# Per-expert weight scales and tables moved from VectorE and ScalarE to GpSimd, with matching reordering of the Gram matmuls and ScalarE steps

A Trainium2 kernel in raw Bass, reviewed for correctness before it was run.

## The reference

~~~python
import numpy as np
import jax
import jax.numpy as jnp
def _softmax(x, axis=-1):
    return jax.nn.softmax(x, axis=axis)
def _gelu(x):
    return jax.nn.gelu(x, approximate=True)
def _silu(x):
    return jax.nn.silu(x)
def _sigmoid(x):
    return jax.nn.sigmoid(x)
def _layernorm(x, axis=-1, eps=1e-05):
    m = jnp.mean(x, axis=axis, keepdims=True)
    v = jnp.var(x, axis=axis, keepdims=True)
    return (x - m) / jnp.sqrt(v + eps)
def _scatter_add(tgt, idx, src, axis=0):
    return tgt.at[idx].add(src)
def _segment_sum(src, seg, n):
    return jax.ops.segment_sum(src, seg, n)
kernel_name = 'mk_sandwich_d1_jaxref_r4_80e32a'
def setup_inputs(seed: int=0):
    np.random.seed(seed)
    _w = jnp.asarray
    def _L0_attn_setup():
        import jax, jax.numpy as jnp
        import numpy as np
        EPS = 1e-06
        def _l2_norm(t):
            inv = 1.0 / jnp.linalg.norm(t, ord=2, axis=-2)
            return t * inv[:, None, :]
        key = jax.random.key(seed)
        ks = jax.random.split(key, 8)
        B, C, D = (16, 512, 256)
        s = 1.0 / np.sqrt(D)
        return {'x': jax.random.normal(ks[0], (B, C, D), dtype=jnp.float32), 'Wq': jax.random.normal(ks[1], (D, D), dtype=jnp.float32) * s, 'bq': jnp.zeros((D,), dtype=jnp.float32), 'Wk': jax.random.normal(ks[2], (D, D), dtype=jnp.float32) * s, 'bk': jnp.zeros((D,), dtype=jnp.float32), 'Wv': jax.random.normal(ks[3], (D, D), dtype=jnp.float32) * s, 'bv': jnp.zeros((D,), dtype=jnp.float32), 'gamma': jax.random.normal(ks[4], (1,), dtype=jnp.float32) * 0.1}
    _L0_attn_in = _L0_attn_setup()
    def _L0_ffn_setup():
        import jax, jax.numpy as jnp
        import numpy as np
        B, S, D, E, H, DO = (4, 512, 256, 8, 1024, 256)
        TOP_K = 2
        LN_EPS = 1e-05
        key = jax.random.key(seed)
        ks = jax.random.split(key, 9)
        s = 0.02
        return {'x': jax.random.normal(ks[0], (B, S, D), dtype=jnp.float32), 'W1': jax.random.normal(ks[1], (E, D, H), dtype=jnp.float32) * s, 'b1': jnp.zeros((E, H), dtype=jnp.float32), 'W2': jax.random.normal(ks[2], (E, H, DO), dtype=jnp.float32) * s, 'b2': jnp.zeros((E, DO), dtype=jnp.float32), 'gate_W': jax.random.normal(ks[3], (D, E), dtype=jnp.float32) * s, 'shared_W': jax.random.normal(ks[4], (D, DO), dtype=jnp.float32) * s, 'shared_b': jnp.zeros((DO,), dtype=jnp.float32), 'gamma': jnp.ones((DO,), dtype=jnp.float32), 'beta': jnp.zeros((DO,), dtype=jnp.float32)}
    _L0_ffn_in = _L0_ffn_setup()
    _d = {'L0_attn_x': _L0_attn_in['x'], 'L0_attn_Wq': _L0_attn_in['Wq'], 'L0_attn_bq': _L0_attn_in['bq'], 'L0_attn_Wk': _L0_attn_in['Wk'], 'L0_attn_bk': _L0_attn_in['bk'], 'L0_attn_Wv': _L0_attn_in['Wv'], 'L0_attn_bv': _L0_attn_in['bv'], 'L0_attn_gamma': _L0_attn_in['gamma'], 'L0_ffn_W1': _L0_ffn_in['W1'], 'L0_ffn_b1': _L0_ffn_in['b1'], 'L0_ffn_W2': _L0_ffn_in['W2'], 'L0_ffn_b2': _L0_ffn_in['b2'], 'L0_ffn_gate_W': _L0_ffn_in['gate_W'], 'L0_ffn_shared_W': _L0_ffn_in['shared_W'], 'L0_ffn_shared_b': _L0_ffn_in['shared_b'], 'L0_ffn_gamma': _L0_ffn_in['gamma'], 'L0_ffn_beta': _L0_ffn_in['beta']}
    _x0 = _d['L0_attn_x']
    _d['L0_attn_x'] = jax.random.normal(jax.random.fold_in(jax.random.key(seed), 1), (8, 512, 256), dtype=_x0.dtype)
    del _x0
    return _d
def reference(L0_attn_x, L0_attn_Wq, L0_attn_bq, L0_attn_Wk, L0_attn_bk, L0_attn_Wv, L0_attn_bv, L0_attn_gamma, L0_ffn_W1, L0_ffn_b1, L0_ffn_W2, L0_ffn_b2, L0_ffn_gate_W, L0_ffn_shared_W, L0_ffn_shared_b, L0_ffn_gamma, L0_ffn_beta):
    def _L0_attn_ref(x, Wq, bq, Wk, bk, Wv, bv, gamma):
        import jax, jax.numpy as jnp
        import numpy as np
        EPS = 1e-06
        def _l2_norm(t):
            inv = 1.0 / jnp.linalg.norm(t, ord=2, axis=-2)
            return t * inv[:, None, :]
        B, C, L = x.shape
        Q = x @ Wq.T + bq
        K = x @ Wk.T + bk
        V = x @ Wv.T + bv
        Q = jnp.transpose(_l2_norm(Q), (0, 2, 1))
        K = _l2_norm(K)
        tailor_sum = 1.0 / (L + jnp.einsum('bnc,bc->bn', Q, jnp.sum(K, axis=-1) + EPS))
        value_sum = jnp.sum(V, axis=-1)[:, :, None]
        matrix = jnp.einsum('bmn,bcn->bmc', K, V)
        matrix_sum = value_sum + jnp.einsum('bnm,bmc->bcn', Q, matrix)
        weight_value = matrix_sum * tailor_sum[:, None, :]
        return x + gamma * weight_value
    def _L0_ffn_ref(x, W1, b1, W2, b2, gate_W, shared_W, shared_b, gamma, beta):
        import jax, jax.numpy as jnp
        import numpy as np
        B, S, D, E, H, DO = (4, 512, 256, 8, 1024, 256)
        TOP_K = 2
        LN_EPS = 1e-05
        d = x.shape[-1]
        flat = x.reshape(-1, d)
        n_exp = gate_W.shape[-1]
        probs = jax.nn.softmax(flat @ gate_W, axis=-1)
        topk_w, topk_idx = jax.lax.top_k(probs, TOP_K)
        topk_w = topk_w / topk_w.sum(axis=-1, keepdims=True)
        combine = (jax.nn.one_hot(topk_idx, n_exp, dtype=flat.dtype) * topk_w[..., None]).sum(axis=1)
        out = 0.5 * jax.nn.gelu(flat @ shared_W + shared_b, approximate=False)
        for e in range(n_exp):
            h = jax.nn.gelu(flat @ W1[e] + b1[e], approximate=False)
            out = out + combine[:, e:e + 1] * (h @ W2[e] + b2[e])
        mean = out.mean(axis=-1, keepdims=True)
        var = ((out - mean) ** 2).mean(axis=-1, keepdims=True)
        out = (out - mean) * jax.lax.rsqrt(var + LN_EPS) * gamma + beta
        return out.reshape(*x.shape[:-1], out.shape[-1])
    x = L0_attn_x
    x = x + _layernorm(_L0_attn_ref(_layernorm(x, axis=-1), L0_attn_Wq, L0_attn_bq, L0_attn_Wk, L0_attn_bk, L0_attn_Wv, L0_attn_bv, L0_attn_gamma), axis=-1)
    x = x + _layernorm(_L0_ffn_ref(_layernorm(x, axis=-1), L0_ffn_W1, L0_ffn_b1, L0_ffn_W2, L0_ffn_b2, L0_ffn_gate_W, L0_ffn_shared_W, L0_ffn_shared_b, L0_ffn_gamma, L0_ffn_beta), axis=-1)
    return x
_drawn_inputs = setup_inputs
def setup_inputs(seed=0):
    import zlib
    import numpy as np
    out = dict(_drawn_inputs(seed))
    spreads = {'L0_attn_bq': (0.0, 2.0),
     'L0_attn_bk': (0.0, 2.0),
     'L0_attn_bv': (0.0, 2.0),
     'L0_ffn_b1': (0.0, 0.1),
     'L0_ffn_b2': (0.0, 0.1),
     'L0_ffn_shared_b': (0.0, 0.1),
     'L0_ffn_gamma': (1.0, 0.2),
     'L0_ffn_beta': (0.0, 0.1)}
    factors = {'L0_attn_Wq': 34.271, 'L0_attn_Wk': 33.859, 'L0_attn_Wv': 36.575}
    for name, (base, spread) in spreads.items():
        noise = np.random.default_rng([zlib.crc32(name.encode()), seed]).standard_normal(out[name].shape)
        drawn = base * np.exp(spread * noise) if base else spread * noise
        out[name] = jnp.asarray(drawn.astype(out[name].dtype))
    for name, factor in factors.items():
        out[name] = (out[name] * factor).astype(out[name].dtype)
    return out
~~~

## The kernel before

This version passed the check below.

Parts that the change does not touch are left out, as marked.

~~~python
from contextlib import ExitStack
import concourse.bass as bass
from concourse import mybir
from concourse.alu_op_type import AluOpType as ALU
ACT = mybir.ActivationFunctionType
AX = mybir.AxisListType
F32 = mybir.dt.float32
F16 = mybir.dt.float16
I32 = mybir.dt.int32
P = 128
EPS_LN = 1e-5
EPS_TAILOR = 1e-6
SX = 2048.0
TOP = 32768.0
ROUTE = 496
PICKS, PLACES = 11, 14
KAPPA = 0.0625
NORMS, TAILOR = 3, 3
SETUP_V = 14
LOW_ROW = 32
EV_BOUNDS, EV = 4, 9
EXP_MASK = 0x7F800000
EXP_FLIP = float(0x7F000000)
BT = 256
HALVES = BT // P
FIRST = 5
ROWS = 6
INNER_GROUPS = ((0, 8), (8, 16), (16, 20), (20, 24), (24, 28), (28, 30), (30, 32))
OUTER_GROUPS = ((0, 8), (8, 12), (12, 20), (20, 24), (24, 28), (28, 30), (30, 32))
def sandwich(nc, x_in, Wq, bq, Wk, bk, Wv, bv, gam, W1, b1, W2, b2, gate_W, shared_W, shared_b, lng, lnb, out):
    B, C, D = x_in.shape
    E, _, H = W1.shape
    T = C // P
    NF = D // P
    NH = H // P
    TOK = B * C
    NG = TOK // P
    UNITS = 2 * TOK // P + E - 1
    NB = -(-UNITS // HALVES)
    PAIRS = 2 * TOK
    RB = TOK // BT
    SLOTS = E * TOK + (HALVES * NB - 2 * TOK // P) * P
    PAD_COLS = SLOTS // P
    KEPT = 7
    LENT = 4
    EARLY = -(-(2 * C * FIRST - E * (BT - 1)) // BT)
    LATER = NB - EARLY
    JOINT = E // HALVES
    SPOTS = HALVES * JOINT + LATER - JOINT
    SITES = EARLY + SPOTS
    RING = B // 2
    SEGS = (B - FIRST + 2) * E
    WE = 2 * NF * H + 2 * NH * D
    DE = D + E
    TURN = list(range(KEPT, E)) + list(range(KEPT))
    AWAY = E - KEPT
    SECOND = (1, 3, 5)
    def dram(name, shape, dt):
        return nc.dram_tensor(name, shape, dt).ap()
# ... lines 60 to 65 left out
    with ctx:
        def sb(name, shape, dt):
            return ctx.enter_context(nc.sbuf_tensor(name, shape, dt))
        def sem(name):
            return ctx.enter_context(nc.semaphore(name))
        W = sb("W", [P, E * WE], F16)
        X = sb("X", [P, NG, D], F32)
# ... lines 73 to 104 left out
        ssq = sb("ssq", [P, 4], F32)
        bnd = sb("bnd", [P, 4], F32)
        scl = sb("scl", [P, 4], F32)
        inv = sb("inv", [P, 4], F32)
        der = sb("der", [P, 4], F32)
        essq = sb("essq", [P, 4], F32)
        ebnd = sb("ebnd", [P, 4], F32)
        escl = sb("escl", [P, 4], F32)
        einv = sb("einv", [P, 4], F32)
        tab = sb("tab", [P, 3, E], F32)
        slot_i = sb("slot_i", [P, B, 2, T], I32)[:, :, :, :]
        pay = sb("pay", [P, B, T, 2, 4], I32)[:, :, :, :, :]
        ej_i = sb("ej_i", [P, SITES], I32)
        tb = sb("tb", [P, ROWS, HALVES, 4], I32)
        gone = sb("gone", [P, E], F32)[:, :]
        lean = sb("lean", [P, 2, HALVES], F32)
        class Carver:
            def __init__(self, pools):
                self.pools = [list(p) for p in pools]
# ... lines 124 to 228 left out
        banks = ctx.enter_context(nc.psum_tensor("banks", [P, 8 * 512], F32))
        PS = [banks[:, i * 512:(i + 1) * 512] for i in range(8)]
        GRAM_PS, TURN_PS, SMALL_PS, COS_PS = PS[0], PS[1], PS[2], PS[5]
        AWQ_PS = PS[3].rearrange("p (f d) -> p f d", f=NF)
        AWK_PS = PS[4].rearrange("p (f d) -> p f d", f=NF)
        MIX_PS = banks[:, 3 * 512:5 * 512].rearrange("p (f n) -> p f n", f=NF)
        Z_PS = banks[:, 6 * 512:8 * 512].rearrange("p (t d) -> p t d", t=T)
        SHARED_PS = [PS[0], PS[1]]
        NORM_AT, EXPERT_AT = 0, 8
# ... lines 238 to 347 left out
        b1_ready = sem("b1_ready")
        shared_low = sem("shared_low")
        awk_ps = sem("awk_ps")
        awq_ps = sem("awq_ps")
        norms_ready = sem("norms_ready")
        xf_ready = sem("xf_ready")
        gap_ready = sem("gap_ready")
        share_ready = sem("share_ready")
        expert_steps = sem("expert_steps")
        expert_roots = sem("expert_roots")
        setup_roots = sem("setup_roots")
        shared_high = sem("shared_high")
        enter_dev = sem("enter_dev")
        enter_factor = sem("enter_factor")
        gq_ready = sem("gq_ready")
        z_dev = sem("z_dev")
        z_factor = sem("z_factor")
        z_shift = sem("z_shift")
        x1_dev = sem("x1_dev")
        x1_factor = sem("x1_factor")
        passed = sem("passed")
# ... lines 369 to 377 left out
        last_mean = sem("last_mean")
        def past(count):
            return max(count, 0) if isinstance(count, int) else count
        def settle(eng):
            eng.sem_inc(passed, 1)
        def chain(eng, name, start):
            count = [0]
            def link(ins):
                count[0] += 1
                ins.then_inc(name, 1)
                eng.wait_ge(name, start + count[0])
            link.count = count
            return link
# ... lines 391 to 420 left out
        LATE_PS = PS[7]
# ... lines 422 to 462 left out
        LEAVE = (1, 0, 3, 2)
# ... lines 464 to 475 left out
        def _(sp):
# ... lines 477 to 481 left out
            def load_w1(i):
                if i == 1:
                    sp.wait_ge(table_init, 16)
                sp.wait_ge(w1_high, freed(i))
                sp.wait_ge(w1_low, freed(i))
                sp.dma_start(staged(i, 0), W1[TURN[i]].rearrange("(f p) n -> p f n", p=P)).then_inc(w1_in[room_of(i)], 16)
            def load_w2(i):
                if i == 1:
                    sp.wait_ge(table_init, 16)
                sp.wait_ge(w2_high, freed(i))
                sp.wait_ge(w2_low, freed(i))
                sp.dma_start(staged(i, 1), W2[TURN[i]].rearrange("(j p) n -> p j n", p=P)).then_inc(w2_in[room_of(i)], 16)
            def put_away(i):
                sp.wait_ge(w1_low, i + 1)
                sp.wait_ge(w2_low, i + 1)
                sp.wait_ge(w1_high, i + 1)
                sp.wait_ge(w2_high, i + 1)
# ... lines 499 to 622 left out
        def _(g):
            g.memset(eps[:, 0:1], EPS_LN / SX / SX).then_inc(consts_set, 1)
            g.memset(eps[:, 2:3], EPS_LN).then_inc(consts_set, 1)
            g.memset(eps[:, 3:4], -0.5).then_inc(consts_set, 1)
            g.memset(ident32, 0.0).then_inc(identity_set, 1)
            g.memset(ones32[:, :], 1.0).then_inc(consts_set, 1)
# ... lines 629 to 636 left out
            g.memset(ones16[:, :], 1.0).then_inc(units_set, 1)
            g.memset(sides, SX).then_inc(units_set, 1)
            g.memset(srow, 0.0).then_inc(units_set, 1)
            g.wait_ge(wide_set, 1)
# ... lines 641 to 670 left out
            def place(b):
# ... lines 672 to 682 left out
                    settle(g)
                    link(g.tensor_copy(slot_i[:, b, k, :], slot_f))
                settle(g)
                for k in range(2):
                    link(g.tensor_scalar(pay[:, b, :, k, 2].bitcast(F32), gap[b % 2], der[:, 1:2], k - 0.5, ALU.mult, ALU.mult))
                assert link.count[0] == PLACES
            def keep_places(b):
                g.wait_ge(placed, PLACES * (b + 1))
                g.tensor_copy(place_then[:, b - FIRST + 1, :], place_of).then_inc(first_placed, 1)
            def write_slots(b, t):
                for k in range(2):
                    g.indirect_dma_start(out=table, out_offset=bass.IndirectOffsetOnAxis(ap=slot_i[:, b, k, t:t + 1], axis=0),
                                         in_=pay[:, b, t, k, :], in_offset=None).then_inc(table_first if b < FIRST else table_rest, 16)
            def gather(j):
                g.wait_ge(rows_in[j % ROWS], rows_landed(j))
                if j == 0:
                    g.wait_ge(xf_stored, 16 * FIRST)
                if j == EARLY:
                    g.wait_ge(xf_stored, 16 * B)
# ... lines 702 to 708 left out
                if j < NB - 1:
                    g.wait_ge(y_ready, HALVES * (j + 1))
                    settle(g)
                for h in range(HALVES):
                    if j == NB - 1:
                        g.wait_ge(y_ready, HALVES * j + h + 1)
                        settle(g)
                    g.indirect_dma_start(out=y_rows, out_offset=bass.IndirectOffsetOnAxis(ap=tb[:, j % ROWS, h, 1:2], axis=0),
                                         in_=y32[:, j % 2 * HALVES + h, :], in_offset=None).then_inc(y_stored[j % 2], 16)
            g.wait_ge(table_init, 16)
            for b in range(B - 2):
                if b + 3 == B:
                    g.wait_ge(cosines_ps, B)
                    gather(0)
                    gather(1)
                place(b)
                if b >= FIRST - 1:
                    keep_places(b)
                g.wait_ge(placed, PLACES * (b + 1))
                settle(g)
                write_slots(b, 0)
                g.wait_ge(mix_ps, b + 3)
                write_slots(b, 1)
                g.wait_ge(z_ps, b + 3)
                write_slots(b, 2)
# ... lines 734 to 752 left out
            def inner_factors(n):
# ... lines 754 to 757 left out
                g.wait_ge(tail_factor, 3 * n + 1)
                g.tensor_tensor(cft[0][:, lo:hi], cft[0][:, lo:hi], eps[:, 3:4].broadcast_to([P, hi - lo]), ALU.pow).then_inc(tail_factor, 1)
                g.wait_ge(tail_factor, 3 * n + 2)
                g.tensor_tensor(shift_i[:, lo:hi], mvt[0][:, lo:hi, 0], cft[0][:, lo:hi], ALU.mult).then_inc(tail_factor, 1)
                g.wait_ge(tail_factor, 3 * n + 3)
                g.tensor_scalar(shift_i[:, lo:hi], shift_i[:, lo:hi], -1.0, None, ALU.mult).then_inc(tail_shift, 1)
            def outer_factors(n):
# ... lines 765 to 768 left out
                g.wait_ge(last_factor, 3 * n + 1)
                g.tensor_tensor(cft[1][:, lo:hi], cft[1][:, lo:hi], eps[:, 3:4].broadcast_to([P, hi - lo]), ALU.pow).then_inc(last_factor, 1)
                g.wait_ge(last_factor, 3 * n + 2)
                g.tensor_tensor(shift_o[:, lo:hi], mvt[1][:, lo:hi, 0], cft[1][:, lo:hi], ALU.mult).then_inc(last_factor, 1)
# ... lines 773 to 824 left out
        @block.tensor
        def _(pe):
            pe.wait_ge(identity_set, 2)
            pe.wait_ge(wqk_shifted, 1)
            for f in range(NF):
                for j in range(2 * NF):
                    mm = pe.transpose(MIX_PS[:, f, j * P:(j + 1) * P], wqk_n[:, (j + NF) % (2 * NF), f * P:(f + 1) * P], ident32)
            mm.then_inc(wqk_turned, 1)
            pe.wait_ge(consts_set, 6)
            def grams(b):
                pe.wait_ge(xs_ready, T * (b + 1))
                pe.wait_ge(gram_ready, b)
                pe.wait_ge(u_ready, past(T * (b - 2)))
                pe.wait_ge(counts_ready, past(b - 2))
                for i in range(NF):
                    for t in range(T):
                        mm = pe.matmul(GRAM_PS[:, i * D:(i + 1) * D], xs[:, t, i * P:(i + 1) * P], xs[:, t, :], start=(t == 0), stop=(t == T - 1))
                mm.then_inc(gram_ps, 1)
            def turn_x(b, f):
                pe.wait_ge(xs_ready, T * (b + 1))
                pe.wait_ge(xT_ready, NF * b + f)
                if f == 0:
                    pe.wait_ge(u_ready, past(T * (b - 2) + 3))
                for t in range(T):
                    mm = pe.transpose(TURN_PS[:, t * P:(t + 1) * P], xs[:, t, f * P:(f + 1) * P], ident32)
                mm.then_inc(x_turned, 1)
            def weigh(b):
# ... lines 852 to 863 left out
            def key_norms(b):
                pe.wait_ge(prod_ready, b + 1)
                pe.wait_ge(norms_ready, 2 * b)
                pe.wait_ge(totals_ready, min(b, E - 1))
                for c in range(NF):
                    for l in range(NF):
# ... lines 870 to 932 left out
            def totals(i):
# ... lines 934 to 936 left out
                pe.matmul(SMALL_PS[:, EXPERT_AT:EXPERT_AT + 3], ones32[:, :], essq[:, 0:3], start=True, stop=True).then_inc(totals_ps, 1)
            def count(b):
                if b + 2 < B:
                    pe.wait_ge(u_ready, T * (b + 1))
# ... lines 941 to 962 left out
            def step(s):
                entering, mixing, leaving, placing, i = tokens(s + 1), tokens(s), tokens(s - 1), tokens(s - 2), expert(s)
                if mixing is not None:
                    weigh(mixing)
                if placing is not None:
                    count(placing)
                if mixing is not None:
                    key_norms(mixing)
                    cosines(mixing)
                if i is not None:
                    totals(i)
                if entering is not None:
                    grams(entering)
                if mixing is not None:
                    mix(mixing)
                if leaving is not None:
                    turn_xf(leaving, 0)
                    turn_xf(leaving, 1)
                    for n in range(3):
                        shared(leaving, n)
                if mixing is not None:
                    turn_mix(mixing)
# ... lines 985 to 1026 left out
            last_step()
            pe.wait_ge(w1_low, E)
            pe.wait_ge(blocks_ready, 1)
            pe.wait_ge(u_ready, T * (B - 1))
            pe.wait_ge(norms_ready, 2 * B)
            pe.wait_ge(totals_ready, E)
            pe.wait_ge(counts_ready, B - 2)
            mine = {}
# ... lines 1035 to 1090 left out
            turn(2)
            pe.wait_ge(w2_low, E)
            down(0, 0)
            turn_xf(B - 1, 0)
# ... lines 1095 to 1120 left out
        def _(a):
            a.wait_ge(consts_set, 6)
            a.preload_act_table(ACT.Sqrt)
            def spread(which, name, need, epsc, scale):
                a.wait_ge(need[0], need[1])
                settle(a)
                a.activation(sd[:, which, :], mv[:, which, :, 1], ACT.Sqrt, bias=eps[:, epsc:epsc + 1], scale=scale).then_inc(name, 1)
            def gram_out(b):
                a.wait_ge(gram_ps, b + 1)
                a.wait_ge(awk_ps, b)
                settle(a)
# ... lines 1132 to 1150 left out
            def norms(b):
                a.wait_ge(norms_ps, b + 1)
                a.wait_ge(norm_steps, NORMS * b)
                settle(a)
                a.activation(kn[:, NF:2 * NF], SMALL_PS[:, NORM_AT:NORM_AT + NF], ACT.Sqrt).then_inc(norms_ready, 1)
            def q_roots(b):
                a.wait_ge(q_norms, NF * (b + 1))
                settle(a)
                a.activation(kn[:, 0:NF], qnorm[:, :], ACT.Sqrt).then_inc(norms_ready, 1)
            def cosines_out(b):
                a.wait_ge(cosines_ps, b + 1)
# ... lines 1162 to 1164 left out
                for l in range(NF):
                    a.activation(gk[:, l, :], COS_PS[:, l * D:(l + 1) * D], ACT.Copy, scale=rk[:, NF + l:NF + l + 1]).then_inc(cosines_ready, 1)
            def mix_scale(b):
                a.wait_ge(mixed, NF * (b + 1))
                a.wait_ge(tailor_steps, TAILOR * (b + 1))
                settle(a)
                for n in range(NF):
                    a.activation(ymix[:, n, :], ymix[:, n, :], ACT.Copy, scale=dn[:, n:n + 1]).then_inc(mix_scaled, 1)
            def xf_high(b):
                a.wait_ge(xf_ready, T * (b + 1))
# ... lines 1175 to 1183 left out
            def shared_out(b, n):
# ... lines 1185 to 1188 left out
                settle(a)
                a.activation(u[:, t, :], shared_bank(b, t)[:, 0:DE], ACT.Copy, scale=der[:, 0:1]).then_inc(u_ready, 1)
            def totals_out(i):
                a.wait_ge(totals_ps, i + 1)
                a.wait_ge(expert_steps, EV * i)
                settle(a)
                a.activation(etot, SMALL_PS[:, EXPERT_AT:EXPERT_AT + 3], ACT.Copy).then_inc(totals_ready, 1)
            def counts_out(b):
                a.wait_ge(counts_ps, b + 1)
# ... lines 1198 to 1200 left out
            def w2_square(i):
                a.wait_ge(w2_in[room_of(i)], landed(i))
                a.wait_ge(totals_ps, i)
                if slot(i) == KEPT - 2:
                    a.wait_ge(w2_low, i)
                if i >= AWAY and LENT <= slot(i) < LENT + AWAY:
                    a.wait_ge(put[slot(i) - LENT], 16)
                settle(a)
                a.activation(w2_part(slot(i), 0), staged(i, 1), ACT.Square, accum_out=essq[:, 1:2]).then_inc(w2_squares, 1)
            def w1_square(i):
                a.wait_ge(w1_in[room_of(i)], landed(i))
                if slot(i) == KEPT - 2:
                    a.wait_ge(w1_low, i)
                settle(a)
                a.activation(w1_part(slot(i), 0), staged(i, 0), ACT.Square, accum_out=essq[:, 0:1]).then_inc(w1_squares, 1)
                a.activation(bsq[:, :], b1T[:, TURN[i] * NH:(TURN[i] + 1) * NH], ACT.Square, accum_out=essq[:, 2:3]).then_inc(w1_squares, 1)
            def expert_scales(i):
                a.wait_ge(expert_steps, EV * i + EV_BOUNDS)
                a.wait_ge(w1_low, i)
                a.wait_ge(w2_low, i)
                settle(a)
                a.activation(escl[:, 0:3], ebnd[:, 0:3], ACT.Sqrt, scale=TOP * TOP).then_inc(expert_roots, 1)
            def w1_highs(i):
                a.wait_ge(expert_steps, EV * i + EV_BOUNDS + 1)
                a.wait_ge(w1_squares, 2 * (i + 1))
                settle(a)
                a.activation(w1_part(slot(i), 0), staged(i, 0), ACT.Copy, scale=escl[:, 0:1]).then_inc(w1_high, 1)
            def w2_highs(i):
                a.wait_ge(expert_steps, EV * i + EV_BOUNDS + 1)
                a.wait_ge(w2_squares, i + 1)
                settle(a)
                a.activation(w2_part(slot(i), 0), staged(i, 1), ACT.Copy, scale=escl[:, 1:2]).then_inc(w2_high, 1)
            def step(s):
                entering, mixing, leaving, placing, i = tokens(s + 1), tokens(s), tokens(s - 1), tokens(s - 2), expert(s)
                after = tokens(s + 2)
                if i is not None:
                    w2_square(i)
                if mixing is not None:
                    xT_out(mixing, 1)
                    uk_out(mixing)
                if leaving is not None:
                    spread(1, z_dev, (z_mean, T * (leaving + 1)), 2, 1.0)
                if mixing is not None:
                    uq_out(mixing)
                if placing is not None:
                    counts_out(placing)
                if mixing is not None:
                    norms(mixing)
                if i is not None:
                    w1_square(i)
                if mixing is not None:
                    q_roots(mixing)
                if i is not None:
                    totals_out(i)
                if leaving is not None:
                    spread(2, x1_dev, (x1_mean, T * (leaving + 1)), 0, 1.0 / SX / SX)
                if mixing is not None:
                    cosines_out(mixing)
                if i is not None:
                    expert_scales(i)
                if leaving is not None:
                    xf_high(leaving)
                if entering is not None:
                    gram_out(entering)
                if i is not None:
                    w2_highs(i)
                if leaving is not None:
                    xfT_out(leaving)
                if i is not None:
# ... lines 1270 to 1294 left out
            a.wait_ge(setup_steps, 10)
            a.activation(scl[:, 0:2], bnd[:, 0:2], ACT.Sqrt, scale=TOP * TOP).then_inc(setup_roots, 1)
            a.wait_ge(setup_steps, 11)
            a.activation(sgs[:, :, 0, 0:D], sh_n, ACT.Copy, scale=scl[:, 0:1]).then_inc(shared_high, 1)
            a.activation(sgs[:, :, 0, D:DE], gate_n, ACT.Copy, scale=scl[:, 1:2]).then_inc(shared_high, 1)
            a.wait_ge(units_set, 3)
            for row in (0, LOW_ROW):
                a.activation(srow[row:row + 1, 0:D], sbias[row:row + 1, :], ACT.Copy, scale=scl[row:row + 1, 0:1]).then_inc(shared_high, 1)
            a.wait_ge(b1_turned, 1)
            a.activation(b1T[:, :], Z_PS[:, 0, 0:E * NH], ACT.Copy).then_inc(b1_ready, 1)
# ... lines 1305 to 1308 left out
            def last_step():
# ... lines 1310 to 1313 left out
                uq_out(b)
                counts_out(b - 2)
                w2_square(E - 1)
                w1_square(E - 1)
                norms(b)
                q_roots(b)
                spread(2, x1_dev, (x1_mean, T * b), 0, 1.0 / SX / SX)
                cosines_out(b)
                totals_out(E - 1)
                expert_scales(E - 1)
                xf_high(b - 1)
                mix_scale(b)
                w1_highs(E - 1)
                w2_highs(E - 1)
                xfT_out(b - 1)
                for n in range(T):
                    shared_out(b - 1, n)
            last_step()
            mine = {}
            def gelu(j, lo, hi):
# ... lines 1334 to 1337 left out
                for m in range(lo, hi):
# ... lines 1339 to 1343 left out
                    for r in range(2):
                        for p, e in enumerate(mine[j]):
                            tile = h32[:, m % 2, r * BT:(r + 1) * BT][:, span(j, p)]
                            a.activation(tile, tile if joint(j) else PS[m][:, r * BT:(r + 1) * BT], ACT.Gelu,
                                         bias=b1T[:, bass.ds(e * NH + 2 * m + r, 1)], scale=tab[:, 0, bass.ds(e, 1)]).then_inc(h_act, 1)
                    if m == 0 and j >= 2:
                        a.wait_ge(y_ps, HALVES * (j - 1))
                    a.wait_ge(h_act, 2 * tiles_done(j, m))
                    for p, e in enumerate(mine[j]):
                        a.activation(hhl[:, j % 2, 2 * m:2 * m + 2, 0, span(j, p)], h32[:, m % 2, :].rearrange("p (r n) -> p r n", r=2)[:, :, span(j, p)],
                                     ACT.Copy, scale=tab[:, 1, bass.ds(e, 1)]).then_inc(h_high, 1)
            def lean_of(j):
                a.wait_ge(rows_in[j % ROWS], rows_landed(j))
# ... lines 1357 to 1364 left out
            def inner_norm(b, lo=0, hi=T):
                a.wait_ge(tail_shift, group_of(INNER_GROUPS, b * T + lo) + 1)
                settle(a)
                for t in range(lo, hi):
                    at0 = b * T + t
                    a.activation(ub[b][:, t, :], ub[b][:, t, :], ACT.Identity, bias=shift_i[:, at0:at0 + 1], scale=cft[0][:, at0:at0 + 1]).then_inc(tail_normed, 1)
            def outer_norm(b, lo=0, hi=T):
                a.wait_ge(last_shift, group_of(OUTER_GROUPS, b * T + lo) + 1)
                settle(a)
                for t in range(lo, hi):
                    at0 = b * T + t
                    a.activation(ub[b][:, t, :], ub[b][:, t, :], ACT.Identity, bias=shift_o[:, at0:at0 + 1], scale=cft[1][:, at0:at0 + 1]).then_inc(last_normed, 1)
            spread(1, z_dev, (z_mean, T * B), 2, 1.0)
            spread(2, x1_dev, (x1_mean, T * B), 0, 1.0 / SX / SX)
            a.preload_act_table(ACT.Gelu)
            a.wait_ge(blocks_ready, 1)
            gelu(0, 0, 2)
            xf_high(B - 1)
            gelu(0, 2, 4)
            lean_of(0)
            gelu(1, 0, 4)
            lean_of(1)
            xfT_out(B - 1)
            gelu(2, 0, 2)
            shared_out(B - 1, 0)
            gelu(2, 2, 4)
# ... lines 1391 to 1421 left out
        def _(v):
# ... lines 1423 to 1432 left out
            def enter_factors(b):
                v.wait_ge(enter_dev, b + 1)
                v.wait_ge(xs_ready, T * b)
                v.reciprocal(cf[:, 0, :], sd[:, 0, :]).then_inc(enter_factor, 1)
                v.scalar_tensor_tensor(mid[:, :], sd[:, 0, :], -KAPPA, mv[:, 0, :, 0], ALU.mult, ALU.add).then_inc(enter_factor, 1)
            def enter(b):
                v.wait_ge(enter_factor, 2 * (b + 1))
                v.wait_ge(gram_ps, b)
                v.wait_ge(x_turned, NF * b)
                for t in range(T):
# ... lines 1443 to 1481 left out
            def residual(b):
                v.wait_ge(z_dev, b + 1)
                v.reciprocal(cf[:, 1, :], sd[:, 1, :]).then_inc(z_factor, 1)
                v.wait_ge(z_factor, b + 1)
                v.scalar_tensor_tensor(c2[:, b * T:(b + 1) * T], mv[:, 1, :, 0], -1.0, cf[:, 1, :], ALU.mult, ALU.mult).then_inc(z_shift, 1)
# ... lines 1487 to 1491 left out
            def leave(b):
                v.wait_ge(x1_dev, b + 1)
                v.wait_ge(xf_ready, T * b)
                v.reciprocal(cf[:, 2, :], sd[:, 2, :]).then_inc(x1_factor, 1)
                v.wait_ge(x1_factor, b + 1)
                v.wait_ge(xf_high_ready, b)
# ... lines 1498 to 1510 left out
            def pick_experts(b):
# ... lines 1512 to 1516 left out
                for k in range(2):
                    link(v.tensor_reduce(best[k], logit, AX.X, ALU.max))
                    link(v.tensor_tensor(match, logit, wide(best[k]), ALU.is_equal))
                    link(v.tensor_tensor(match, match, below, ALU.mult))
                    link(v.tensor_reduce(red, match, AX.X, ALU.min))
                    link(v.tensor_tensor(pick[b % 2][k], match, wide(red), ALU.is_equal))
                    if k == 0:
                        link(v.scalar_tensor_tensor(logit, pick[b % 2][0], -3e38, logit, ALU.mult, ALU.add))
                assert link.count[0] == PICKS
                v.tensor_tensor(both, pick[b % 2][0], pick[b % 2][1], ALU.add).then_inc(both_ready, 1)
                v.tensor_tensor(gap[b % 2], best[1], best[0], ALU.subtract).then_inc(gap_ready, 1)
            def expert_bounds(i):
                link = chain(v, expert_steps, EV * i)
                v.wait_ge(totals_ready, i + 1)
                v.wait_ge(expert_roots, i)
                link(v.scalar_tensor_tensor(ebnd[:, 2:3], etot[:, 0:1], float(D), etot[:, 2:3], ALU.mult, ALU.add))
                link(v.tensor_scalar(ebnd[:, 0:2], etot[:, 0:2], 1e-24, None, ALU.max))
                link(v.tensor_scalar(ebnd[:, 2:3], ebnd[:, 2:3], 2.0, 1e-24, ALU.mult, ALU.max))
                link(v.reciprocal(ebnd[:, 0:3], ebnd[:, 0:3]))
                assert link.count[0] == EV_BOUNDS
            def expert_tables(i):
                e = TURN[i]
                link = chain(v, expert_steps, EV * i + EV_BOUNDS)
                v.wait_ge(expert_roots, i + 1)
                link(v.tensor_scalar(escl[:, 0:3].bitcast(I32), escl[:, 0:3].bitcast(I32), EXP_MASK, None, ALU.bitwise_and))
                link(v.tensor_scalar(einv[:, 0:3].bitcast(I32), escl[:, 0:3].bitcast(I32), -1.0, EXP_FLIP, ALU.mult, ALU.add))
                link(v.tensor_scalar(tab[:, 0, e:e + 1], einv[:, 0:1], 1.0 / SX, None, ALU.mult))
                link(v.tensor_copy(tab[:, 1, e:e + 1], escl[:, 2:3]))
                link(v.tensor_tensor(tab[:, 2, e:e + 1], einv[:, 1:2], einv[:, 2:3], ALU.mult))
                assert link.count[0] == EV - EV_BOUNDS
            def w1_lows(i):
                v.wait_ge(w1_high, i + 1)
                v.scalar_tensor_tensor(w1_part(slot(i), 1), staged(i, 0), escl[:, 0:1], w1_part(slot(i), 0), ALU.mult, ALU.subtract).then_inc(w1_low, 1)
            def w2_lows(i):
                v.wait_ge(w2_high, i + 1)
                v.scalar_tensor_tensor(w2_part(slot(i), 1), staged(i, 1), escl[:, 1:2], w2_part(slot(i), 0), ALU.mult, ALU.subtract).then_inc(w2_low, 1)
            def block_of(count):
                return block_no[:, 0:count].unsqueeze(2).broadcast_to([P, count, E])
            def first_chosen():
                link = chain(v, block_steps, 0)
                v.wait_ge(first_placed, 1)
                v.wait_ge(block_consts, 7)
# ... lines 1559 to 1642 left out
            def step(s):
# ... lines 1644 to 1652 left out
                    products(mixing)
                if leaving is not None:
                    residual(leaving)
                if mixing is not None:
                    query_norms(mixing)
                if leaving is not None:
                    x1_stats(leaving)
                if mixing is not None:
                    inverses(mixing)
                if i is not None:
                    expert_bounds(i)
                if leaving is not None:
                    leave(leaving)
                if i is not None:
                    expert_tables(i)
                if mixing is not None:
                    tailor_factors(mixing)
                if leaving is not None:
                    xf_low(leaving)
                if mixing is not None:
                    mix_out(mixing)
                    tailor(mixing)
                if leaving is not None:
                    xfT_out(leaving)
# ... lines 1677 to 1687 left out
            def last_step():
                b = B - 1
                attended(b - 1)
                products(b)
                first_blocks()
                residual(b - 1)
                query_norms(b)
                x1_stats(b - 1)
                inverses(b)
                tailor_factors(b)
                leave(b - 1)
                expert_bounds(E - 1)
                expert_tables(E - 1)
                tailor(b)
                mix_out(b)
                xf_low(b - 1)
                mixT_out(b)
                w1_lows(E - 1)
                xfT_out(b - 1)
            enter_stats(0)
            link = chain(v, setup_steps, 0)
            for j, (n, w, need) in enumerate(((2 * NF, wqk_n, (wqk_in, 64)), (NF, wv1[:, :, 0:D], (wv_in, 16)))):
                at_ = slice(j * 2 * NF, j * 2 * NF + n)
# ... lines 1711 to 1714 left out
                link(v.tensor_scalar(wsum[:, at_], wsum[:, at_], 1.0 / D, None, ALU.mult))
                v.tensor_tensor(w, w, wsum[:, at_].unsqueeze(2).broadcast_to([P, n, D]), ALU.add).then_inc((wqk_shifted, wv_shifted)[j], 1)
                if j == 0:
                    step(-1)
# ... lines 1719 to 1741 left out
            def split(j, lo, hi):
# ... lines 1743 to 1748 left out
                for m in range(lo, hi):
                    for p, e in enumerate(mine[j]):
                        o = [hhl[:, j % 2, 2 * m:2 * m + 2, k, span(j, p)] for k in range(2)]
                        src = h32[:, m % 2, :].rearrange("p (r n) -> p r n", r=2)[:, :, span(j, p)]
                        v.wait_ge(h_high, tiles_done(j, m) - parts(j) + p + 1)
                        v.scalar_tensor_tensor(o[1], src, tab[:, 1, bass.ds(e, 1)], o[0], ALU.mult, ALU.subtract).then_inc(h_low, 1)
            def add_parts(j, m):
                v.wait_ge(h_ps, NH // 2 * j + m + 1)
# ... lines 1757 to 1765 left out
            def result(j):
# ... lines 1767 to 1770 left out
                for p, e in enumerate(mine[j]):
                    yq = y32[:, j % 2 * HALVES + p:j % 2 * HALVES + p + n, :]
                    v.scalar_tensor_tensor(yq, PS[5 + j % 2][:, :].rearrange("p (h d) -> p h d", h=HALVES)[:, p:p + n, :], tab[:, 2, bass.ds(e, 1)],
                                           b2e[:, bass.ds(e * D, D)].unsqueeze(1).broadcast_to([P, n, D]), ALU.mult, ALU.add).then_inc(y_biased, 1)
                v.wait_ge(lean_ready, j + 1)
                v.tensor_scalar(lean[:, j % 2, :], lean[:, j % 2, :], 1.0, None, ALU.add).then_inc(share_ready, 1)
# ... lines 1777 to 1813 left out
            def gamma_beta(b, lo=0, hi=T):
                v.wait_ge(tail_normed, T * b + hi)
                v.wait_ge(tail_rows_in, 16 * 2)
                o = ub[b][:, lo:hi, :]
                v.tensor_tensor(o, o, lngb[:, 0, :].unsqueeze(1).broadcast_to([P, hi - lo, D]), ALU.mult).then_inc(tail_gamma, 1)
                v.wait_ge(tail_gamma, b + 1 + lo // 2)
                v.tensor_tensor(o, o, lngb[:, 1, :].unsqueeze(1).broadcast_to([P, hi - lo, D]), ALU.add).then_inc(tail_beta, 1)
            def add_six():
                v.wait_ge(tail_in[B - 2], 16 * 2)
                v.wait_ge(u_gelu, B - 1)
                for k in range(2):
                    v.tensor_tensor(ub[B - 2], ub[B - 2], six_y[k], ALU.add).then_inc(six_sum, 1)
                    v.wait_ge(six_sum, k + 1)
            def add_last(lo, hi):
                o = ub[B - 1][:, lo:hi, :]
                for k in range(2):
                    v.tensor_tensor(o, o, last_y[k][:, lo:hi, :], ALU.add).then_inc(final_sum, 1)
                    v.wait_ge(final_sum, lo + k + 1)
            attended(B - 1)
            residual(B - 1)
            turned_block(0)
            x1_stats(B - 1)
            w2_lows(E - 1)
            turned_block(1)
            leave(B - 1)
            split(0, 0, 2)
            xf_low(B - 1)
            split(0, 2, 4)
            xfT_out(B - 1)
            turned_block(2)
# ... lines 1844 to 1914 left out
_OUT = ((8, 512, 256), "float32")
_INS = ["L0_attn_x", "L0_attn_Wq", "L0_attn_bq", "L0_attn_Wk", "L0_attn_bk", "L0_attn_Wv", "L0_attn_bv", "L0_attn_gamma",
        "L0_ffn_W1", "L0_ffn_b1", "L0_ffn_W2", "L0_ffn_b2", "L0_ffn_gate_W", "L0_ffn_shared_W", "L0_ffn_shared_b",
        "L0_ffn_gamma", "L0_ffn_beta"]
def kernel(**inputs):
# ... lines 1920 to 1925 left out
    for name in _INS:
        a = _np.ascontiguousarray(inputs[name])
        arrays[f"in_{name}"] = a
        args.append(nc.dram_tensor(f"in_{name}", a.shape, _mybir.dt.from_np(a.dtype), kind="ExternalInput").ap())
    args.append(nc.dram_tensor("out_0", _OUT[0], _mybir.dt.from_np(_np.dtype(_OUT[1])), kind="ExternalOutput").ap())
# ... lines 1931 to 1934 left out
~~~

## The change

The power-of-two scales for each expert's fp16 weight split, and the three table columns derived from them, are now computed wholly on GpSimd, taking small work off VectorE and one Sqrt off ScalarE. A `pow` with exponent -0.5 replaces reciprocal plus square root, and a multiply, round and multiply on the float's bit pattern replaces the bitwise mask. TensorE issues half of the next batch's Gram product before the expert totals so that it has work while the squares finish. ScalarE's `x1_dev` spread moves ahead of `totals_out`, and both later table readers wait for all expert steps.

~~~diff
--- before.py
+++ after.py
@@ -17,10 +17,11 @@
 KAPPA = 0.0625
 NORMS, TAILOR = 3, 3
 SETUP_V = 14
 LOW_ROW = 32
-EV_BOUNDS, EV = 4, 9
+EV_MASKED, EV = 7, 11
 EXP_MASK = 0x7F800000
+EXP_ONE = float(0x00800000)
 EXP_FLIP = float(0x7F000000)
 BT = 256
 HALVES = BT // P
 FIRST = 5
@@ -110,8 +111,9 @@
         essq = sb("essq", [P, 4], F32)
         ebnd = sb("ebnd", [P, 4], F32)
         escl = sb("escl", [P, 4], F32)
         einv = sb("einv", [P, 4], F32)
+        eexp = sb("eexp", [P, 4], I32)
         tab = sb("tab", [P, 3, E], F32)
         slot_i = sb("slot_i", [P, B, 2, T], I32)[:, :, :, :]
         pay = sb("pay", [P, B, T, 2, 4], I32)[:, :, :, :, :]
         ej_i = sb("ej_i", [P, SITES], I32)
@@ -353,9 +355,8 @@
         xf_ready = sem("xf_ready")
         gap_ready = sem("gap_ready")
         share_ready = sem("share_ready")
         expert_steps = sem("expert_steps")
-        expert_roots = sem("expert_roots")
         setup_roots = sem("setup_roots")
         shared_high = sem("shared_high")
         enter_dev = sem("enter_dev")
         enter_factor = sem("enter_factor")
@@ -688,8 +689,29 @@
                 assert link.count[0] == PLACES
             def keep_places(b):
                 g.wait_ge(placed, PLACES * (b + 1))
                 g.tensor_copy(place_then[:, b - FIRST + 1, :], place_of).then_inc(first_placed, 1)
+            def expert_tables(i):
+                e = TURN[i]
+                g.wait_ge(totals_ready, i + 1)
+                g.wait_ge(w1_low, i)
+                g.wait_ge(w2_low, i)
+                settle(g)
+                link = chain(g, expert_steps, EV * i)
+                g.tensor_scalar(ebnd[:, 0:2], etot[:, 0:2], 1e-24, 1.0 / TOP / TOP, ALU.max, ALU.mult).then_inc(expert_steps, 1)
+                link.count[0] += 1
+                link(g.tensor_scalar(ebnd[:, 2:3], etot[:, 0:1], float(D), None, ALU.mult))
+                link(g.tensor_tensor(ebnd[:, 2:3], ebnd[:, 2:3], etot[:, 2:3], ALU.add))
+                link(g.tensor_scalar(ebnd[:, 2:3], ebnd[:, 2:3], 2.0 / TOP / TOP, 1e-24 / TOP / TOP, ALU.mult, ALU.max))
+                link(g.tensor_tensor(escl[:, 0:3], ebnd[:, 0:3], eps[:, 3:4].broadcast_to([P, 3]), ALU.pow))
+                link(g.tensor_scalar(eexp[:, 0:3], escl[:, 0:3].bitcast(I32), 1.0 / EXP_ONE, -0.5, ALU.mult, ALU.add))
+                link(g.tensor_scalar(escl[:, 0:3].bitcast(I32), eexp[:, 0:3], EXP_ONE, None, ALU.mult))
+                assert link.count[0] == EV_MASKED
+                link(g.tensor_scalar(einv[:, 0:3].bitcast(I32), escl[:, 0:3].bitcast(I32), -1.0, EXP_FLIP, ALU.mult, ALU.add))
+                link(g.tensor_scalar(tab[:, 0, e:e + 1], einv[:, 0:1], 1.0 / SX, None, ALU.mult))
+                link(g.tensor_copy(tab[:, 1, e:e + 1], escl[:, 2:3]))
+                link(g.tensor_tensor(tab[:, 2, e:e + 1], einv[:, 1:2], einv[:, 2:3], ALU.mult))
+                assert link.count[0] == EV
             def write_slots(b, t):
                 for k in range(2):
                     g.indirect_dma_start(out=table, out_offset=bass.IndirectOffsetOnAxis(ap=slot_i[:, b, k, t:t + 1], axis=0),
                                          in_=pay[:, b, t, k, :], in_offset=None).then_inc(table_first if b < FIRST else table_rest, 16)
@@ -714,14 +736,19 @@
                         g.wait_ge(y_ready, HALVES * j + h + 1)
                         settle(g)
                     g.indirect_dma_start(out=y_rows, out_offset=bass.IndirectOffsetOnAxis(ap=tb[:, j % ROWS, h, 1:2], axis=0),
                                          in_=y32[:, j % 2 * HALVES + h, :], in_offset=None).then_inc(y_stored[j % 2], 16)
+            expert_tables(0)
+            expert_tables(1)
             g.wait_ge(table_init, 16)
             for b in range(B - 2):
                 if b + 3 == B:
                     g.wait_ge(cosines_ps, B)
+                    expert_tables(E - 1)
                     gather(0)
                     gather(1)
+                if b + 3 < B:
+                    expert_tables(b + 2)
                 place(b)
                 if b >= FIRST - 1:
                     keep_places(b)
                 g.wait_ge(placed, PLACES * (b + 1))
@@ -830,17 +857,18 @@
                 for j in range(2 * NF):
                     mm = pe.transpose(MIX_PS[:, f, j * P:(j + 1) * P], wqk_n[:, (j + NF) % (2 * NF), f * P:(f + 1) * P], ident32)
             mm.then_inc(wqk_turned, 1)
             pe.wait_ge(consts_set, 6)
-            def grams(b):
+            def grams(b, lo=0, hi=NF):
                 pe.wait_ge(xs_ready, T * (b + 1))
                 pe.wait_ge(gram_ready, b)
                 pe.wait_ge(u_ready, past(T * (b - 2)))
                 pe.wait_ge(counts_ready, past(b - 2))
-                for i in range(NF):
+                for i in range(lo, hi):
                     for t in range(T):
                         mm = pe.matmul(GRAM_PS[:, i * D:(i + 1) * D], xs[:, t, i * P:(i + 1) * P], xs[:, t, :], start=(t == 0), stop=(t == T - 1))
-                mm.then_inc(gram_ps, 1)
+                if hi == NF:
+                    mm.then_inc(gram_ps, 1)
             def turn_x(b, f):
                 pe.wait_ge(xs_ready, T * (b + 1))
                 pe.wait_ge(xT_ready, NF * b + f)
                 if f == 0:
@@ -968,12 +996,14 @@
                     count(placing)
                 if mixing is not None:
                     key_norms(mixing)
                     cosines(mixing)
+                if entering is not None:
+                    grams(entering, 0, 1)
                 if i is not None:
                     totals(i)
                 if entering is not None:
-                    grams(entering)
+                    grams(entering, 1, NF)
                 if mixing is not None:
                     mix(mixing)
                 if leaving is not None:
                     turn_xf(leaving, 0)
@@ -1213,21 +1243,15 @@
                     a.wait_ge(w1_low, i)
                 settle(a)
                 a.activation(w1_part(slot(i), 0), staged(i, 0), ACT.Square, accum_out=essq[:, 0:1]).then_inc(w1_squares, 1)
                 a.activation(bsq[:, :], b1T[:, TURN[i] * NH:(TURN[i] + 1) * NH], ACT.Square, accum_out=essq[:, 2:3]).then_inc(w1_squares, 1)
-            def expert_scales(i):
-                a.wait_ge(expert_steps, EV * i + EV_BOUNDS)
-                a.wait_ge(w1_low, i)
-                a.wait_ge(w2_low, i)
-                settle(a)
-                a.activation(escl[:, 0:3], ebnd[:, 0:3], ACT.Sqrt, scale=TOP * TOP).then_inc(expert_roots, 1)
             def w1_highs(i):
-                a.wait_ge(expert_steps, EV * i + EV_BOUNDS + 1)
+                a.wait_ge(expert_steps, EV * i + EV_MASKED)
                 a.wait_ge(w1_squares, 2 * (i + 1))
                 settle(a)
                 a.activation(w1_part(slot(i), 0), staged(i, 0), ACT.Copy, scale=escl[:, 0:1]).then_inc(w1_high, 1)
             def w2_highs(i):
-                a.wait_ge(expert_steps, EV * i + EV_BOUNDS + 1)
+                a.wait_ge(expert_steps, EV * i + EV_MASKED)
                 a.wait_ge(w2_squares, i + 1)
                 settle(a)
                 a.activation(w2_part(slot(i), 0), staged(i, 1), ACT.Copy, scale=escl[:, 1:2]).then_inc(w2_high, 1)
             def step(s):
@@ -1249,16 +1273,14 @@
                 if i is not None:
                     w1_square(i)
                 if mixing is not None:
                     q_roots(mixing)
+                if leaving is not None:
+                    spread(2, x1_dev, (x1_mean, T * (leaving + 1)), 0, 1.0 / SX / SX)
                 if i is not None:
                     totals_out(i)
-                if leaving is not None:
-                    spread(2, x1_dev, (x1_mean, T * (leaving + 1)), 0, 1.0 / SX / SX)
                 if mixing is not None:
                     cosines_out(mixing)
-                if i is not None:
-                    expert_scales(i)
                 if leaving is not None:
                     xf_high(leaving)
                 if entering is not None:
                     gram_out(entering)
@@ -1319,9 +1341,8 @@
                 q_roots(b)
                 spread(2, x1_dev, (x1_mean, T * b), 0, 1.0 / SX / SX)
                 cosines_out(b)
                 totals_out(E - 1)
-                expert_scales(E - 1)
                 xf_high(b - 1)
                 mix_scale(b)
                 w1_highs(E - 1)
                 w2_highs(E - 1)
@@ -1377,8 +1398,9 @@
             spread(1, z_dev, (z_mean, T * B), 2, 1.0)
             spread(2, x1_dev, (x1_mean, T * B), 0, 1.0 / SX / SX)
             a.preload_act_table(ACT.Gelu)
             a.wait_ge(blocks_ready, 1)
+            a.wait_ge(expert_steps, EV * E)
             gelu(0, 0, 2)
             xf_high(B - 1)
             gelu(0, 2, 4)
             lean_of(0)
@@ -1524,27 +1546,8 @@
                         link(v.scalar_tensor_tensor(logit, pick[b % 2][0], -3e38, logit, ALU.mult, ALU.add))
                 assert link.count[0] == PICKS
                 v.tensor_tensor(both, pick[b % 2][0], pick[b % 2][1], ALU.add).then_inc(both_ready, 1)
                 v.tensor_tensor(gap[b % 2], best[1], best[0], ALU.subtract).then_inc(gap_ready, 1)
-            def expert_bounds(i):
-                link = chain(v, expert_steps, EV * i)
-                v.wait_ge(totals_ready, i + 1)
-                v.wait_ge(expert_roots, i)
-                link(v.scalar_tensor_tensor(ebnd[:, 2:3], etot[:, 0:1], float(D), etot[:, 2:3], ALU.mult, ALU.add))
-                link(v.tensor_scalar(ebnd[:, 0:2], etot[:, 0:2], 1e-24, None, ALU.max))
-                link(v.tensor_scalar(ebnd[:, 2:3], ebnd[:, 2:3], 2.0, 1e-24, ALU.mult, ALU.max))
-                link(v.reciprocal(ebnd[:, 0:3], ebnd[:, 0:3]))
-                assert link.count[0] == EV_BOUNDS
-            def expert_tables(i):
-                e = TURN[i]
-                link = chain(v, expert_steps, EV * i + EV_BOUNDS)
-                v.wait_ge(expert_roots, i + 1)
-                link(v.tensor_scalar(escl[:, 0:3].bitcast(I32), escl[:, 0:3].bitcast(I32), EXP_MASK, None, ALU.bitwise_and))
-                link(v.tensor_scalar(einv[:, 0:3].bitcast(I32), escl[:, 0:3].bitcast(I32), -1.0, EXP_FLIP, ALU.mult, ALU.add))
-                link(v.tensor_scalar(tab[:, 0, e:e + 1], einv[:, 0:1], 1.0 / SX, None, ALU.mult))
-                link(v.tensor_copy(tab[:, 1, e:e + 1], escl[:, 2:3]))
-                link(v.tensor_tensor(tab[:, 2, e:e + 1], einv[:, 1:2], einv[:, 2:3], ALU.mult))
-                assert link.count[0] == EV - EV_BOUNDS
             def w1_lows(i):
                 v.wait_ge(w1_high, i + 1)
                 v.scalar_tensor_tensor(w1_part(slot(i), 1), staged(i, 0), escl[:, 0:1], w1_part(slot(i), 0), ALU.mult, ALU.subtract).then_inc(w1_low, 1)
             def w2_lows(i):
@@ -1658,14 +1661,10 @@
                 if leaving is not None:
                     x1_stats(leaving)
                 if mixing is not None:
                     inverses(mixing)
-                if i is not None:
-                    expert_bounds(i)
                 if leaving is not None:
                     leave(leaving)
-                if i is not None:
-                    expert_tables(i)
                 if mixing is not None:
                     tailor_factors(mixing)
                 if leaving is not None:
                     xf_low(leaving)
@@ -1695,10 +1694,8 @@
                 x1_stats(b - 1)
                 inverses(b)
                 tailor_factors(b)
                 leave(b - 1)
-                expert_bounds(E - 1)
-                expert_tables(E - 1)
                 tailor(b)
                 mix_out(b)
                 xf_low(b - 1)
                 mixT_out(b)
@@ -1830,8 +1827,9 @@
                     v.tensor_tensor(o, o, last_y[k][:, lo:hi, :], ALU.add).then_inc(final_sum, 1)
                     v.wait_ge(final_sum, lo + k + 1)
             attended(B - 1)
             residual(B - 1)
+            v.wait_ge(expert_steps, EV * E)
             turned_block(0)
             x1_stats(B - 1)
             w2_lows(E - 1)
             turned_block(1)
~~~

## The check

The check is the build for the chip, then a run in the instruction-level simulator with its race detector on. The run must end, and the outputs must be finite and agree with the reference within bounds. The ways it can end:

A. it passes
B. a data race: two accesses to the same memory (SBUF, PSUM or DRAM) that nothing orders, a PSUM bank conflict among them
C. a semaphore race: a wait that different increments can meet, or an increment or clear that is not ordered with a wait and can change what the wait sees
D. deadlock or hang: instructions wait on each other for ever, whether the build finds the cycle, the simulator stops, or the run times out
E. NaN or inf turns up in an output or on the way
F. wrong values: finite, but they differ from the reference by more than the check allows
G. a read of memory that was never written or still holds another tile's data, or an access out of bounds
H. the build refuses the kernel: no space, an operand or instruction that the hardware rules do not allow, or a check of the builder such as low-precision accumulation
I. the chip stops the program with an error

## The review, before the run

**Step counts.** `expert_tables` increments once by hand (`link.count[0] += 1`) and then links. The masked scale is step 7 (`EV_MASKED`) and the last table column is step 11 (`EV`). The first linked wait asks for `EV*i + 2`, so it needs both unchained writes of `ebnd`. Every later step waits for its predecessor. GpSimd runs experts 0 and 1 before the loop, 2 to 6 at b = 0..4 and 7 at b = 5. That is eight in order, so the final count is 88, which is what both `EV * E` waits ask.

**Buffers.**
- `etot`: ScalarE rewrites it only after `expert_steps >= EV*i`, when all of GpSimd's reads for i-1 are done. GpSimd reads after `totals_ready >= i+1`. Safe.
- `escl`: GpSimd overwrites it after `w1_low >= i` and `w2_low >= i`. Each low waits for its high, so ScalarE's and VectorE's reads for i-1 are closed. New readers wait for step 7, directly on ScalarE or through `w1_high`/`w2_high` on VectorE. Safe.
- `ebnd`, `einv`, `eexp`: now touched by GpSimd alone, with waits between steps. Columns 0:3 are all written before they are read.
- `tab`: ScalarE waits for 88 before the first `gelu`. VectorE waits for it before `turned_block(0)`, ahead of `split` and `result`.
- `eps[:, 3:4]`: set by GpSimd. ScalarE waits `consts_set` 6 before it can ever raise `totals_ready`, so the read is ordered.

**Orderings lost with the old waits.** VectorE no longer waits on `totals_ready` or `expert_roots`. `norms_ready`, `x1_dev` and `xf_high_ready` still place it behind the relevant ScalarE work. `cosines_out` scales by `rk`, the inverse norms from VectorE, and precedes everything that followed `expert_scales`. No buffer visibly relied on the removed edges.

**Deadlock.** This deserves the least trust, because ScalarE's `w2_highs(s)` now hangs on GpSimd's program order.
- Before `expert_tables(s)`, GpSimd must finish iteration b = s-3. That needs, among others, `place(s-3)`, `mix_ps >= s` and `z_ps >= s`, these three for batch s-1 or earlier. ScalarE's `spread(1, z_dev, ...)` for that batch already precedes `w1_square(s)` and so totals(s).
- `place(s-2)` comes after `expert_tables(s)`. `counts_out(s-2)` should need at most `place(s-3)`, which is earlier.
- Experts 0 and 1 run before `table_init` is waited on. That wait guards only the later scatters.
- At b = 5 the tables come after `cosines_ps >= 8` and before `gather(0)`. `w2_lows(6)` is not in VectorE's `last_step`, so it has already run.

**Gram split.** `grams(entering, 0, 1)` now precedes `totals`, so totals depend on `xs_ready` for s+1. The old code already issued all of `grams` before `mix`, and VectorE's `mix_out` waits on `mix`. `enter` therefore sits ahead of that in VectorE order and does not wait on totals. The two column groups of the bank still open and close in turn. `gram_ps` rises once, on the second half. Totals write a different bank.

**ScalarE reorder.** `spread(2)` before `totals_out` needs only `x1_stats`, which never followed totals.

**Numerics.** `1/TOP/TOP` is 2^-30, exact, and `1e-24/2^30` is about 9e-34, a normal fp32. `pow(-0.5)` gives TOP/sqrt(bound), as before. The bits times 2^-23, minus 0.5 and rounded, give the exponent. Ties, or a truncating conversion, move it by at most one. `einv` comes from the same masked bits, so the scaling still cancels and only one bit of split precision is at stake. A one-step rise is confined to mantissas within about 2^-17 of the top. The product e·2^23 is exact in fp32. As the Trainium skill's VectorE page states, immediates are fp32 and integers are computed in fp32. GpSimd already uses `pow` with this broadcast.

**Space.** `eexp` adds 16 bytes per partition. The budget is not fully visible, but many such small tensors already exist.

Chances: A 77%, B 5%, C 2%, D 6%, E 1%, F 4%, G 1%, H 3%, I 1%.

Forecast: A

## The result

The version passed the check. It also gave the right result on a Trainium2 chip.

## Which parts matter

Each of these was run through the same check:

- the change without its part at lines 692 to 724 (from `def write_slots(b, t):`) of the kernel before: deadlocked ("DeadlockException: Deadlock detected! / simulate(): machine quiescent with 7 timeline(s) still parked — deadlock: /   core 0 I-19669: parked on SemWait { wait: SyncWait { sync_type: semaphore, id: 233, ant_name: Some("expert_steps"), wait_mode: sem_ge_imm, wait_value: Some(7), wait_reg: None }, receive_overhead_ns: 4 }")

## Why

**One producer, counted to the end.** `expert_steps` is now raised only in GpSimd's `expert_tables`. It rises once by hand (`link.count[0] += 1`) and ten times through `link`, so eleven per expert.

`expert_tables(0)` and `expert_tables(1)` run before the loop. `expert_tables(b + 2)` runs at b = 0 to 4 and `expert_tables(E - 1)` at b = 5, where `b + 3 == B`. That makes eight calls, in expert order, and a final count of 88, which is what both `EV * E` waits ask.

The run without the GpSimd part decides that this producer is needed. It ended with a wait for `expert_steps` at value 7. In the printed code that is `EV * 0 + EV_MASKED`, the wait of `w1_highs(0)` or `w2_highs(0)`. The message names no engine, and nothing was left to raise the semaphore, so this was a missing producer, not a cycle. It does not test where the calls stand.

**Placement of the calls.** Iteration b = i-3 comes before `expert_tables(i)` in GpSimd order and waits for `mix_ps` and `z_ps` at i. ScalarE's `spread(1, z_dev, ...)` for batch i-1 precedes `w1_square(i)` (taking `expert(s)` as s; its lines are left out, and so are the lines of `last_step` where that spread for expert 7 would stand), so these waits rest on work earlier than expert i's totals.

At b = 5, `cosines_ps >= 8` comes before `expert_tables(7)`. ScalarE's `last_step` runs `cosines_out(7)`, which waits for the same count, before `totals_out(7)`, so `totals_ready >= 8` already implied it.

A later call, for instance after `place(b)` or the gathers, would make the weight splits wait for more. Whether that deadlocks is not run.

**Buffers used again.** `etot` is rewritten only after `a.wait_ge(expert_steps, EV * i)`, when the previous call is finished. `escl` is rewritten only after `w1_low` and `w2_low` reach i, and each low waits for its high. Leaving those two waits out is not run. The high copies wait for step 7, after the exponent is made pure, and not for the raw `pow` result of step 5.

**Tables.** GpSimd now writes `tab`, while VectorE and ScalarE read it in the expert stage. `v.wait_ge(expert_steps, EV * E)` before `turned_block(0)` and `a.wait_ge(expert_steps, EV * E)` before `gelu(0, 0, 2)` order all columns. Either one left out is not run.

**Gram split.** Column group 0 finishes its T matmuls before group 1 starts. Under the Trainium skill's PSUM page, a starting matmul clears the bank's written bits but not its data, so group 0's finished sums stay. `totals` writes `SMALL_PS`, another bank. `if hi == NF:` keeps `gram_ps` at one rise per batch; an unguarded rise would let `gram_out` start early (not run).

All four waits of `grams` now also stand before `totals`; `gram_ready`, `u_ready` and `counts_ready` ask for earlier batches, and `xs_ready` for the entering one. The printed part of VectorE's `step`, from `products` to `mix_out`, holds no `enter`, and the matmuls already had to precede `mix`.

**Numbers.** `pow(-0.5)` on bounds divided by TOP² gives the old TOP/sqrt(bound). The floor becomes about 9e-34, still a normal fp32. The bits times 2^-23, less 0.5, round to the biased exponent, and the exponent times 2^23 is exact. A rise of one step needs a mantissa within about 2^-17 of the top, so the largest scaled weight stays near 32768, below fp16's limit. A truncating conversion would lower the scale by one step where the mantissa fraction is below one half, and a tie at a fraction of about zero can do the same. `einv` flips the same clean bits, so the factor cancels either way. Flipping before step 7 would not in general give a true inverse.

**Not settled.** Which rounding the conversion uses does not show. Many waits lie in lines left out, and only one part was tested by removal.

## On a chip

The version also gave the right result on a Trainium2 chip, so for this input the output was right in that run. Among the things a simulator pass alone would leave open are the rounding of the fp32 to int32 conversion and the accuracy of `pow` on GpSimd; by the code's own arithmetic a one-step change of exponent cancels through `einv`. Which of the roundings the chip uses is shown nowhere.

## The review in hindsight

The forecast was right. The deciding step was the count of eight calls at eleven increments each against `EV * E`, together with the trace of GpSimd's program order before each `expert_tables(s)`. The run without the GpSimd part shows that without these calls nothing brings `expert_steps` to 7.

Two steps were thinner than they could be. For b = 5 the review notes the position after `cosines_ps >= 8` without closing it. `cosines_out(b)` stands before `totals_out(E - 1)` in ScalarE's `last_step` and waits for the same count, so the edge adds nothing.

For the arithmetic the review cites the VectorE page ("immediates are fp32 and integers are computed in fp32"), but the instructions run on GpSimd. The page that carries the point is the GPSIMD engine page, which says the ordinary elementwise path computes in fp32.

## What to carry to other kernels

When small work moves to another engine, count every increment of its semaphore over all calls, including those before the loop and in special trips, and match the total to every new wait; here, leaving out the moved part left a wait at 7 with no producer. Then list what the new engine must finish before each call and check that none of it depends on the call's own result. Where two column groups share a PSUM bank, close one before the next starts: as the skill's PSUM page has it, a starting matmul clears the bits of the whole bank on the quadrants it writes.
